# A change to a kernel

A Trainium2 kernel in raw Bass. Each change is traced through the code before it is run; then its result is given, and at the end why.

## The inputs

From the reference program:

~~~python
kernel_name = 'mk_adaln_d2_jaxref_r8_2b6df9'
~~~

The reference program's inputs, by name, type and shape:

~~~text
L0_attn_x: float32 [2, 512, 512]
L0_attn_wq: float32 [512, 4096]
L0_attn_wk: float32 [512, 1024]
L0_attn_wv: float32 [512, 1024]
L0_attn_wo: float32 [4096, 512]
L0_ffn_W: float32 [512, 512]
L0_ffn_bias: float32 [512]
L0_ffn_A: float32 [16, 16, 512]
L0_ffn_Bf: float32 [16, 512, 16]
L0_ffn_coeffs: float32 [16]
L0_ffn_scales: float32 [16]
L0_c: float32 [2, 512]
L0_wmod: float32 [512, 3072]
L1_attn_Wq_down: float32 [512, 64]
L1_attn_Wq_up: float32 [64, 512]
L1_attn_Wq_rope: float32 [512, 8192]
L1_attn_Wkv_down: float32 [512, 64]
L1_attn_Wk_up: float32 [64, 512]
L1_attn_Wv_up: float32 [64, 512]
L1_attn_Wk_rope: float32 [512, 64]
L1_attn_Wo: float32 [512, 512]
L1_ffn_base_W: float32 [512, 512]
L1_ffn_base_b: float32 [512]
L1_ffn_router_W: float32 [15, 512]
L1_ffn_router_b: float32 [15]
L1_ffn_A: float32 [8, 16, 512]
L1_ffn_B: float32 [8, 512, 16]
L1_ffn_expert_map: int32 [15]
L1_c: float32 [2, 512]
L1_wmod: float32 [512, 3072]
~~~

## The kernel

This version passes the check below. Parts that the changes do not touch are left out, as marked.

~~~python
from contextlib import ExitStack
import concourse.bass as bass
from concourse import mybir
F32 = mybir.dt.float32
F32R = mybir.dt.float32r
I32 = mybir.dt.int32
ALU = mybir.AluOpType
ACT = mybir.ActivationFunctionType
AX = mybir.AxisListType
P = 128
B, S, D = 2, 512, 512
KT = D // P
TB = S // P
NT = B * TB
# ... lines 15 to 22 left out
H1, HD1, LAT, ROPE = 128, 4, 64, 64
PAIRS = H1 // 2
UNITS = PAIRS * B
EARLY = B * (KT - 1)
TAIL = UNITS - 10
CR = 4 * HD1
SLOTS = [(0, 0), (0, 1), (1, 0), (1, 1), (0, 2), (0, 3), (1, 2), (1, 3)]
E1, R1 = 8, 16
F_PAD = 256
G_PAD = 1280
W_PAD = 720
NR = 2 * E1 - 1
SCALING = 2.0
def exists(v, n):
    return not isinstance(v, int) or 0 <= v < n
def wait(eng, sem, v):
    if not isinstance(v, int) or v > 0:
        eng.wait_ge(sem, v)
def adaln_two_layers(nc, a, out):
    x_in, out_t = (v.rearrange("b (t p) d -> p (b t) d", p=P) for v in (a["L0_attn_x"], out))
    scratch = lambda name, shape: nc.dram_tensor(name, shape, F32, kind="Internal").ap()
# ... lines 44 to 49 stand in the diff
            return lambda name, shape, dt=F32: stack.enter_context(nc.sbuf_tensor(name, shape, dt))
        sb = sbuf_in(ctx)
        sem = lambda name: ctx.enter_context(nc.semaphore(name))
        bank = [ctx.enter_context(nc.psum_tensor(f"bank{i}", [P, 512], F32)) for i in range(8)]
        x = sb("x", [P, NT, D])
        hT_hi = sb("hT_hi", [P, KT, B * S], F32R)
        hT_lo = sb("hT_lo", [P, KT, B * S], F32R)
        ident = sb("ident", [P, P])
        cT = sb("cT", [P, 2, B, KT])
        silu_e = sb("silu_e", [P, 2, B, KT])
        silu_d = sb("silu_d", [P, 2, B, KT])
        rowsum = sb("rowsum", [P, 32])
        with ExitStack() as early:
            sbe = sbuf_in(early)
# ... lines 64 to 73 left out
        l0 = ctx.enter_context(ExitStack())
        sb0 = sbuf_in(l0)
# ... lines 76 to 98 left out
        with ExitStack() as pro:
            sbp = sbuf_in(pro)
# ... lines 101 to 114 left out
        l0.close()
        gate = sb("gate", [P, 3, B, D])
        pre = ctx.enter_context(ExitStack())
        sbq = sbuf_in(pre)
        dn = sbq("dn", [P, KT, P])
        kr = sbq("kr", [P, KT, P])
        dn_hi = sbq("dn_hi", [P, KT, P], F32R)
        dn_lo = sbq("dn_lo", [P, KT, P], F32R)
        kr_hi = sbq("kr_hi", [P, KT, P], F32R)
        kr_lo = sbq("kr_lo", [P, KT, P], F32R)
        up = sbq("up", [P, D])
        vup = sbq("vup", [P, D])
        lat = sbq("lat", [P, B * S])
        with ExitStack() as rows1:
            modrow1 = sbuf_in(rows1)("modrow1", [P, 4, D])
        c_hi = sbq("c_hi", [P, 4, S], F32R)
        c_lo = sbq("c_lo", [P, 4, S], F32R)
        f0 = ctx.enter_context(ExitStack())
        sbf = sbuf_in(f0)
        sbf("f_pad", [P, F_PAD])
        fw = sbf("fw", [P, KT, D])
        fbf = sbf("fbf", [P, KT, ER0])
        fa = sbf("fa", [P, 2, D])
        fco = sbf("fco", [16, 2])
        fcw = sbf("fcw", [16, 1])
        fer = sbf("fer", [P, 2])
        expand = sbf("expand", [16, ER0])
        sbf("w_pad", [P, W_PAD])
        wm1 = sbf("wm1", [P, 3, KT, D])
        xn1 = sbf("xn1", [P, NT, D])
        full1 = sbf("full1", [P, 4, S])
        fbias = sbf("fbias", [P, D])
# ... lines 147 to 153 left out
        fg = sbf("fg", [P, 2, D])
        f0.close()
        l1 = ctx.enter_context(ExitStack())
        sb1 = sbuf_in(l1)
        sb1("l_pad", [P, F_PAD])
        k2 = sb1("k2", [P, B, 2, S], F32R)
        km = sb1("km", [P, B, 2, S], F32R)
        q2 = sb1("q2", [P, 4, 2, S], F32R)
        vp = sb1("vp", [P, 2, TB, 2, 32])
        mcol = sb1("mcol", [P, 2, 4, 32], F32R)
        wst = sb1("wst", [P, 2, KT, P])
        mrow = sb1("mrow", [P, 2, 4 * 32])
        k1 = sb1("k1", [P, B, S], F32R)
        vc = sb1("vc", [P, NT, H1 * HD1])
        q1 = sb1("q1", [P, 4, 2, S], F32R)
        pT = sb1("pT", [P, 8, S])
        wr_hi = sb1("wr_hi", [P, 2, KT, P], F32R)
        wr_lo = sb1("wr_lo", [P, 2, KT, P], F32R)
        ost = sb1("ost", [P, 2, S])
        l1.close()
        pre.close()
        f1 = ctx.enter_context(ExitStack())
        sbg = sbuf_in(f1)
        oo_hi = sbg("oo_hi", [P, KT - 1, B * S], F32R)
        oo_lo = sbg("oo_lo", [P, KT - 1, B * S], F32R)
        num0 = sbg("num0", [P, 2, S])
        dnm0 = sbg("dnm0", [P, 2, S])
        num1 = sbg("num1", [P, 2, S])
        oo3_hi = sbg("oo3_hi", [P, B * S], F32R)
# ... lines 183 to 188 stand in the diff
        sbh = sbuf_in(g1)
        xn2 = sbh("xn2", [P, NT, D])
        full2 = sbh("full2", [P, 4, S])
        lg = sbh("lg", [P, NT, NR])
        lmax = sbh("lmax", [P, NT])
        lsum = sbh("lsum", [P, NT])
        lrec = sbh("lrec", [P, NT])
        prob = sbh("prob", [P, NT, NR])
        cmpg = sbh("cmpg", [P, NT, NR, NR])
        cmpe = sbh("cmpe", [P, NT, NR, NR])
        rank = sbh("rank", [P, NT, NR])
        kept = sbh("kept", [P, NT, 16])
# ... lines 201 to 217 left out
        lb = sbh("lb", [P, KT, E1, R1])
        lbT_hi = sbh("lbT_hi", [P, D], F32R)
        lbT_lo = sbh("lbT_lo", [P, D], F32R)
        bbias = sbh("bbias", [P, D])
        rbias = sbh("rbias", [P, NR])
        emap_i = sbh("emap_i", [16, 1], I32)
        emap = sbh("emap", [16, 1])
        ecol = sbh("ecol", [16, P])
        ehot = sbh("ehot", [16, P])
        before = sbh("before", [P, NR, NR])
        g1.close()
        NORM = [(xn0, full0, 0, 0), (xn1, full1, 0, 2), (xn1, full1, 1, 0), (xn2, full2, 1, 2)]
# ... lines 230 to 236 stand in the diff
        mod_mm, mod_row, mod_used, col_ready = (sem(n) for n in ("mod_mm", "mod_row", "mod_used", "col_ready"))
        gate_step, gate_rows, gate_bc, gate_ready = (sem(n) for n in ("gate_step", "gate_rows", "gate_bc", "gate_ready"))
        ln_stats, ln_aggr, ln_eps, ln_std, ln_rstd, ln_norm, ln_trans, ln_full, ln_hi, ln_lo, ln_lo_odd = (
            sem(f"ln_{n}") for n in ("stats", "aggr", "eps", "std", "rstd", "norm", "trans", "full", "hi", "lo", "lo_odd"))
        kv_loaded, q_loaded, wo_loaded = sem("kv_loaded"), sem("q_loaded"), sem("wo_loaded")
        w_hi_done, w_split, wo_hi_done, wo_split = sem("w_hi_done"), sem("w_split"), sem("wo_hi_done"), sem("wo_split")
        proj_done, proj_free = sem("proj_done"), sem("proj_free")
        rope_sum, rope_hi, rope_split, v_hi_done = sem("rope_sum"), sem("rope_hi"), sem("rope_split"), sem("v_hi_done")
        scores0, rowmax0, masked0, exp0, rden0, probs0 = (sem(n) for n in ("scores0", "rowmax0", "masked0", "exp0", "rden0", "probs0"))
        trans0, pT_hi_done, pT_split, pv0 = sem("trans0"), sem("pT_hi_done"), sem("pT_split"), sem("pv0")
        oT_hi_done, oT_split, wo_mm, wo_gated, attn0_added = (sem(n) for n in ("oT_hi_done", "oT_split", "wo_mm", "wo_gated", "attn0_added"))
        f_loaded, f_cw, f_er_mm, f_er, f_as, fbias_loaded = (sem(n) for n in ("f_loaded", "f_cw", "f_er_mm", "f_er", "f_as", "fbias_loaded"))
        f_tr, f_trs, f_mg, f_hi, f_split = (sem(n) for n in ("f_tr", "f_trs", "f_mg", "f_hi", "f_split"))
        f_mm, f_bias, f_gated, f_added = (sem(n) for n in ("f_mm", "f_bias", "f_gated", "f_added"))
        pre_loaded, pre_hi, pre_split, lat_mm, lat_ready = (sem(n) for n in ("pre_loaded", "pre_hi", "pre_split", "lat_mm", "lat_ready"))
        kr_mm, kr_hi_done, kr_split, zeroed = sem("kr_mm"), sem("kr_hi_done"), sem("kr_split"), sem("zeroed")
        c_mm, c_hi_done, c_split, vc_mm, vc_ready = (sem(n) for n in ("c_mm", "c_hi_done", "c_split", "vc_mm", "vc_ready"))
        c_stored = [sem(f"c_stored{i}") for i in range(4)]
        wr_loaded = [sem(f"wr_loaded{i}") for i in range(2)]
        wr_hi_done, wr_split = sem("wr_hi_done"), sem("wr_split")
        qr_mm, q2_hi, q1_hi, q1_split = sem("qr_mm"), sem("q2_hi"), sem("q1_hi"), sem("q1_split")
        mc_loaded, k2c_loaded, m_loaded = ([sem(f"{n}{i}") for i in range(2)] for n in ("mc_loaded", "k2c_loaded", "m_loaded"))
        ones_set = sem("ones_set")
        max_mm, max_done, m_turned = sem("max_mm"), sem("max_done"), sem("m_turned")
        scores1, exp1, pv1, vp_ready, o_copied = (sem(n) for n in ("scores1", "exp1", "pv1", "vp_ready", "o_copied"))
        o_stored = [sem(f"o_stored{i}") for i in range(2)]
        sums_loaded = [sem(f"sums_loaded{b}") for b in range(B)]
        o_added, o_rden, o_normed, oo_hi_done, oo_split, o_last, o_last_den = (
            sem(n) for n in ("o_added", "o_rden", "o_normed", "oo_hi_done", "oo_split", "o_last", "o_last_den"))
        wo1_loaded, wo1_hi_done, wo1_split, wo1_mm, wo1_gated, attn1_added = (
            sem(n) for n in ("wo1_loaded", "wo1_hi_done", "wo1_split", "wo1_mm", "wo1_gated", "attn1_added"))
        g_loaded, g_tr, g_hi, g_lo, g_const = (sem(n) for n in ("g_loaded", "g_tr", "g_hi", "g_lo", "g_const"))
        r_part, r_copied, r_mm, r_step, r_exp, r_kept, r_ktr, r_ktc = (
            sem(n) for n in ("r_part", "r_copied", "r_mm", "r_step", "r_exp", "r_kept", "r_ktr", "r_ktc"))
        r_wmm, r_wexp, r_hmm, r_hfull, r_hhi, r_hlo = (sem(n) for n in ("r_wmm", "r_wexp", "r_hmm", "r_hfull", "r_hhi", "r_hlo"))
        g_mm, g_bias, g_gated, g_added, stored = (sem(n) for n in ("g_mm", "g_bias", "g_gated", "g_added", "stored"))
        spare = sem("spare")
# ... lines 274 to 287 left out
            return ps if i != KT + 2 else ps.rearrange("p (k n) -> p k n", k=KT)[:, :, 0:NR]
        X_ADDED = [(attn0_added, NT * HKV), (f_added, NT), (attn1_added, NT)]
        wq, wk, wv, wo = a["L0_attn_wq"], a["L0_attn_wk"], a["L0_attn_wv"], a["L0_attn_wo"]
        wq_v, wk_v, wv_v = (w.rearrange("(k p) n -> p k n", p=P) for w in (wq, wk, wv))
        wo_v = wo.rearrange("(h p) n -> p h n", p=P)
        wr_v = a["L1_attn_Wq_rope"].rearrange("(k p) n -> p k n", p=P)
        wmod_v = [a[f"L{l}_wmod"].rearrange("(p k) n -> p k n", k=KT) for l in range(2)]
        W_TILE = {"K": 0, "V": 1, "Q0": 2, "Q1": 3, "Q2": 4, "Q3": 5}
        ROPE_NO = {"K": 0, "Q0": 1, "Q1": 2, "Q2": 3, "Q3": 4}
        block = ctx.enter_context(nc.Block())
        @block.sync
        def _(sp):
# ... lines 300 to 306 stand in the diff
                sp.dma_start(WM[l][:, i % 3], wmod_v[l][:, :, c * D:(c + 1) * D]).then_inc(wm_loaded[i % 3], 16)
            def hold(semaphore, v):
                if not isinstance(v, int) or v > 0:
                    sp.wait_ge(semaphore, v)
                    sp.sem_inc(spare, 1)
            def load_kv(n):
                if exists(n, HKV):
                    hold(w_split, 6 * n)
                    sp.dma_start(st_kv[:, 0], wk_v[:, :, bass.ts(n, HD)]).then_inc(kv_loaded, 16)
                    sp.dma_start(st_kv[:, 1], wv_v[:, :, bass.ts(n, HD)]).then_inc(kv_loaded, 16)
                    sp.dma_start(st_q[:], wq_v[:, :, bass.ts(n, GQ * HD)]).then_inc(q_loaded, 16)
            def load_wo(n):
                if exists(n, HKV):
# ... lines 320 to 357 left out
                sp.dma_start(dn[:, :, w * LAT:(w + 1) * LAT], a[name].rearrange("(k p) n -> p k n", p=P)).then_inc(pre_loaded, 16)
            for w in range(2):
                sp.dma_start(kr[:, :, w * ROPE:(w + 1) * ROPE],
                             a["L1_attn_Wk_rope"].rearrange("(k p) n -> p k n", p=P)).then_inc(pre_loaded, 16)
            sp.dma_start(up[0:LAT], a["L1_attn_Wq_up"]).then_inc(pre_loaded, 16)
            sp.dma_start(up[LAT:P], a["L1_attn_Wk_up"]).then_inc(pre_loaded, 16)
            sp.dma_start(vup[LAT:P], a["L1_attn_Wv_up"]).then_inc(pre_loaded, 16)
            def load_rope_weights(p, par):
                if exists(p, PAIRS):
                    hold(wr_split, p - 1)
                    sp.dma_start(wst[:, par], wr_v[:, :, bass.ts(p, P)]).then_inc(wr_loaded[par], 16)
# ... lines 369 to 374 stand in the diff
                        i = 2 * b + w
                        sp.wait_ge(c_split, 4 * m + i + 1)
                        for g, src in enumerate((c_hi, c_lo)):
                            sp.dma_start(halves[g, 32 * m:32 * m + 32], src[:, i].bitcast(F32)).then_inc(c_stored[i], 16)
            def rows(h):
                return slice(ROPE, ROPE + CR) if h == 0 else slice(0, CR)
            def key_rows(v):
                return v.rearrange("o g c s -> (g c) o s").broadcast_to([2 * HD1, 2, S])
            def query_rows(v):
                return v.rearrange("o c g s -> o (c g) s").broadcast_to([2, 2 * HD1, S])
            def maxrow(h):
                return ROPE + CR if h == 0 else CR
            def period(u, k):
                v, vb = u + 1, (k + 1) % 2
                if exists(v, UNITS):
# ... lines 390 to 394 left out
                if exists(v, UNITS):
# ... lines 396 to 405 left out
                if exists(v, UNITS):
                    vb = (k + 1) % 2
                    hold(o_copied, v + 1)
# ... lines 409 to 414 left out
                if exists(v, UNITS):
# ... lines 416 to 420 left out
            def pairs(u, k, ahead):
                if isinstance(u, int):
# ... lines 423 to 428 left out
            for i in range(4):
                sp.wait_ge(c_stored[i], 32)
# ... lines 431 to 439 left out
            for i in range(4):
                sp.wait_ge(c_stored[i], 32 * KT)
# ... lines 442 to 445 left out
            def load_sums(n):
                b, m = n % 2, n // 2
                for par in range(2):
                    for dst, r in zip(SUMS[b], (0, HD1)):
                        sp.dma_start(dst[:, par], o_d[b, 32 * m:32 * m + 32, par, r:r + HD1]).then_inc(sums_loaded[b], 16)
# ... lines 451 to 460 left out
            for u in range(TAIL, UNITS + 1):
                n = u - TAIL
                if n < EARLY:
                    wait(sp, oo_split, n - 1)
                    load_sums(n)
                if u == UNITS:
                    load_last_sums(0)
                period(u, u % 4)
                if u == UNITS - 5:
                    sp.wait_ge(wr_split, PAIRS)
                    load_wo1((0, 1))
                if u == UNITS - 3:
# ... lines 473 to 478 stand in the diff
            sp.dma_start(rw[0:NR], a["L1_ffn_router_W"]).then_inc(g_loaded, 16)
            for k in range(KT):
                sp.dma_start(lb[:, k], a["L1_ffn_B"].rearrange("e (k p) r -> k p e r", p=P)[k]).then_inc(g_loaded, 16)
            for dst, name in ((bbias, "L1_ffn_base_b"), (rbias, "L1_ffn_router_b")):
                sp.dma_start(dst[:], a[name].rearrange("(o n) -> o n", o=1).partition_broadcast(P)
                             .rearrange("p o n -> p (o n)")).then_inc(g_loaded, 16)
            sp.dma_start(emap_i[0:NR], a["L1_ffn_expert_map"].rearrange("(e o) -> e o", o=1)).then_inc(g_loaded, 16)
            sp.dma_start(ecol[:], a["expert_of_column"]).then_inc(g_loaded, 16)
            sp.dma_start(before[:].rearrange("p n m -> p (n m)"),
                         a["entry_before"].rearrange("n m -> (n m)").rearrange("(o k) -> o k", o=1).partition_broadcast(P)
                         .rearrange("p o n -> p (o n)")).then_inc(g_loaded, 16)
# ... lines 490 to 494 left out
        def _(pool):
# ... lines 496 to 530 left out
            def kv_head(n, last):
                for b in range(B):
                    half = 2 * n + b
                    if not (isinstance(n, int) and n == 0 and b == 0):
# ... lines 535 to 560 left out
            for t in range(NT):
                pool.wait_ge(f_gated, t + 1)
                pool.tensor_tensor(x[:, t], x[:, t], fg[:, t % 2], ALU.add).then_inc(f_added, 1)
# ... lines 564 to 574 left out
            pool.memset(vp[:], 0.0).then_inc(zeroed, 1)
# ... lines 576 to 579 left out
            pool.memset(vp[:, :, :, :, HD1:2 * HD1], 1.0).then_inc(zeroed, 1)
            def split_rope_weights(p, par):
                if exists(p, PAIRS):
# ... lines 583 to 609 left out
                        .then_inc(wo1_split, 1)
            sums_add(0)
            for n in range(EARLY):
                if n in (1, 3):
                    split_rope_weights(PAIRS - 2 + n // 2, n // 2)
                sums_times(n)
                if n + 1 < EARLY:
                    sums_add(n + 1)
                sums_low(n)
            wo1_low((0, 1))
            wo1_low((2, 3))
            for b in range(B):
# ... lines 622 to 627 stand in the diff
            for b in range(B):
                norm(3, b)
            for t in range(NT):
                pool.wait_ge(g_gated, t + 1)
                pool.tensor_tensor(x[:, t], x[:, t], gg[:, t % 2], ALU.add).then_inc(g_added, 1)
        @block.scalar
        def _(act):
            act.wait_ge(cond_loaded, 32)
            act.activation(silu_e[:], cT[:], ACT.Exp, scale=-1.0).then_inc(silu_exp, 1)
            def mod_rows(l, chunks):
                for c in chunks:
                    i = 6 * l + c
# ... lines 640 to 651 left out
            def norm(ph, b):
# ... lines 653 to 655 left out
                for j in range(KT * b, KT * b + KT):
# ... lines 657 to 659 left out
                    act.activation(full[:, j % 4], norm_bank(ph, j)[:], ACT.Identity, bias=modc[:, l, v, k, b:b + 1],
                                   scale=modc[:, l, v + 1, k, b:b + 1]).then_inc(ln_full, 1)
# ... lines 662 to 674 left out
            def exps(slot, qb):
# ... lines 676 to 678 left out
                for h in range(GQ):
                    e = act.activation(probs[:, i, h, c], probs[:, i, h, c], ACT.Exp, bias=nmax[:, i, h:h + 1], scale=1.0,
                                       accum_out=den[:, i, h:h + 1])
                e.then_inc(exp0, 1)
            def weights_high(slot, qb):
                act.wait_ge(trans0, slot + 1)
                for kb in range(1 if qb == 0 else 0, 2):
                    e = act.activation(pT_hi[:, kb], bank[2 + kb][:], ACT.Copy)
                e.then_inc(pT_hi_done, 1)
            def kv_head(n, last):
                for b in range(B):
# ... lines 690 to 693 left out
                    if isinstance(n, int) and n == 0 and b == 0:
# ... lines 695 to 762 left out
            for b in range(B):
                act.wait_ge(kr_mm, b + 1)
                act.activation(k1[:, b], bank[6 + b][:], ACT.Copy)
                act.activation(km[0:ROPE, b, 0], bank[6 + b][0:ROPE], ACT.Copy)
                act.activation(km[ROPE:P, b, 1], bank[6 + b][ROPE:P], ACT.Copy).then_inc(kr_hi_done, 1)
            def content_high(m):
                for i in range(4):
                    act.wait_ge(c_mm, 4 * m + i + 1)
                    wait(act, c_stored[i], 32 * m)
                    act.activation(c_hi[:, i], bank[i][:], ACT.Copy).then_inc(c_hi_done, 1)
            content_high(0)
            for t in range(NT):
# ... lines 775 to 780 stand in the diff
                    act.activation(q2[0:ROPE, k % 4, 0], bank[6][0:ROPE], ACT.Copy)
                    act.activation(q2[ROPE:P, k % 4, 1], bank[6][ROPE:P], ACT.Copy).then_inc(q2_hi, 1)
            def q_high_again(z, k):
                if exists(z, UNITS):
                    act.wait_ge(q2_hi, z + 1)
                    act.activation(q1[0:ROPE, k % 4, 0], q2[0:ROPE, k % 4, 0], ACT.Copy)
                    act.activation(q1[ROPE:P, k % 4, 1], q2[ROPE:P, k % 4, 1], ACT.Copy).then_inc(q1_hi, 1)
            def period(u, k, pair):
                q_high(u + 2, k + 2)
                if isinstance(u, int) and 0 < u + 3 < KT:
                    content_high(u + 3)
# ... lines 792 to 806 stand in the diff
                for k in range(2, 6):
                    period(4 * g + k, k, lambda n, k=k: 2 * g + (k + n) // 2)
            def sums_high(n):
                b, m = n % 2, n // 2
                at = slice(b * S, (b + 1) * S)
                act.wait_ge(o_normed, n + 1)
                src = SUMS[b][0][:, 0]
                dst = oo_hi[:, m, at] if m < KT - 1 else oo3_hi[:, at]
                act.activation(dst, src, ACT.Copy).then_inc(oo_hi_done, 1)
            def wo1_high(ks):
                act.wait_ge(qr_mm, UNITS)
                act.wait_ge(wo1_loaded, 16 * (ks[-1] + 1))
                for k in ks:
                    act.activation(wo1_hi[:, k], wst[:, k % 2].rearrange("p k n -> p (k n)"), ACT.Copy).then_inc(wo1_hi_done, 1)
            for u in range(TAIL, UNITS + 1):
# ... lines 822 to 824 left out
                if u == UNITS - 3:
                    wo1_high((0, 1))
                if u == UNITS - 2:
# ... lines 828 to 844 left out
            act.activation(prob[:], lg[:], ACT.Exp).then_inc(r_exp, 1)
# ... lines 846 to 848 left out
            for b in range(B):
                act.wait_ge(r_wmm, b + 1)
                act.activation(wexp[:, b * S:(b + 1) * S], bank[(4, 7)[b]][:], ACT.Copy, scale=SCALING).then_inc(r_wexp, 1)
# ... lines 852 to 855 left out
        def _(dve):
# ... lines 857 to 870 left out
            def clamp_gates(l):
                src, sign, g = gate_sums(l), GSIGN[l][0:2 * 32], GROWS[l]
                dve.wait_ge(mod_used, 6 * l + 6)
                dve.tensor_scalar(sign, src, 0.0, 2.0, ALU.is_ge, ALU.mult).then_inc(gate_step, 1)
                dve.wait_ge(gate_step, 3 * l + 1)
                dve.tensor_scalar(sign, sign, -1.0, None, ALU.add).then_inc(gate_step, 1)
                dve.wait_ge(gate_step, 3 * l + 2)
                dve.tensor_tensor(g[:], src, sign, ALU.mult).then_inc(gate_step, 1)
                dve.wait_ge(gate_step, 3 * l + 3)
                dve.scalar_tensor_tensor(g[:], g[:], 0.25, sign, ALU.max, ALU.mult).then_inc(gate_rows, 1)
            def norm_stats(ph, b, part=range(TB)):
# ... lines 882 to 888 stand in the diff
                    dve.bn_stats(stats[:, t], x[:, t]).then_inc(ln_stats, 1)
                if TB - 1 not in part:
                    return
                for t in tiles:
                    dve.wait_ge(ln_stats, NT * ph + t + 1)
                    dve.bn_aggr(mean_var[:, t], stats[:, t]).then_inc(ln_aggr, 1)
                dve.wait_ge(ln_aggr, NT * ph + TB * (b + 1))
                at = slice(TB * b, TB * b + TB)
                dve.tensor_scalar(var_eps[:, at], mean_var[:, at, 1], EPS, None, ALU.add).then_inc(ln_eps, 1)
            def norm_rows(ph, b):
                at = slice(TB * b, TB * b + TB)
# ... lines 900 to 914 left out
            def split_weights(n, tiles):
                for m in tiles:
# ... lines 917 to 921 left out
                    if not isinstance(n, int) or n > 0:
# ... lines 923 to 925 left out
            def split_wo(n):
                dve.wait_ge(wo_loaded, 16 * n + 16)
                wait(dve, wo_mm, 8 * n)
                dve.tensor_copy(wo_hi[:], st_wo[:]).then_inc(wo_hi_done, 1)
            def evacuate(half, name, b):
# ... lines 931 to 942 left out
                wait(dve, rope_split, 5 * half + ROPE_NO[name] - 1)
# ... lines 944 to 946 left out
            def mask(slot, qb):
# ... lines 948 to 950 left out
                dve.sem_inc(spare, 1)
                for h in range(GQ):
                    ps = bank[h // 2][:, (h % 2) * 2 * P:(h % 2 + 1) * 2 * P]
                    e = dve.tensor_tensor_reduce(probs[:, i, h, c], ps[:, c], window[:, c], float(HD) ** -0.5, -3e38, ALU.add, ALU.max,
# ... lines 955 to 967 left out
            def weights_low(slot, qb):
                dve.wait_ge(pT_hi_done, slot + 1)
                for kb in range(1 if qb == 0 else 0, 2):
                    e = dve.tensor_tensor(pT_lo[:, kb], bank[2 + kb][:], pT_hi[:, kb].bitcast(F32), ALU.subtract)
# ... lines 972 to 976 left out
            def gate_attention(slot, b):
                dve.wait_ge(wo_mm, slot + 1)
                if isinstance(slot, int) and slot == 0:
                    dve.wait_ge(gate_ready, 1)
                wait(dve, attn0_added, slot)
                dve.tensor_tensor(gated[:], bank[5][:], gate_a0[:, b], ALU.mult).then_inc(wo_gated, 1)
            def kv_head(n, last):
                for b in range(B):
                    half, slot, nb = 2 * n + b, 8 * n + 4 * b, 1 - b
                    more = not (last and b == 1)
                    if not (isinstance(n, int) and n == 0 and b == 0):
# ... lines 988 to 1078 left out
            for t in range(NT):
# ... lines 1080 to 1084 left out
                wait(dve, f_added, t - 1)
# ... lines 1086 to 1096 left out
            def split_rope_weights(p, par, use):
                if exists(p, PAIRS):
                    dve.wait_ge(wr_loaded[par], 16 * use + 16)
                    wait(dve, qr_mm, 2 * p - 2)
# ... lines 1101 to 1103 left out
            for b in range(B):
                dve.wait_ge(kr_hi_done, b + 1)
                dve.tensor_tensor(k2[0:ROPE, b, 0], bank[6 + b][0:ROPE], k1[0:ROPE, b].bitcast(F32), ALU.subtract)
                dve.tensor_tensor(k2[ROPE:P, b, 1], bank[6 + b][ROPE:P], k1[ROPE:P, b].bitcast(F32), ALU.subtract).then_inc(kr_split, 1)
            def content_low(m):
                for i in range(4):
                    dve.wait_ge(c_hi_done, 4 * m + i + 1)
                    dve.tensor_tensor(c_lo[:, i], bank[i][:], c_hi[:, i].bitcast(F32), ALU.subtract).then_inc(c_split, 1)
            content_low(0)
            dve.wait_ge(vc_ready, NT)
            def q_low(z, k):
                if exists(z, UNITS):
                    dve.wait_ge(q2_hi, z + 1)
                    dve.tensor_tensor(q1[ROPE:P, k % 4, 0], bank[6][0:ROPE], q2[0:ROPE, k % 4, 0].bitcast(F32), ALU.subtract)
                    dve.tensor_tensor(q1[0:ROPE, k % 4, 1], bank[6][ROPE:P], q2[ROPE:P, k % 4, 1].bitcast(F32), ALU.subtract)\
                       .then_inc(q1_split, 1)
            def sums_reciprocal(n, part):
                if exists(n, EARLY):
# ... lines 1122 to 1126 left out
            def maxima(w, k, use, n=-1):
                if exists(w, UNITS):
                    wait(dve, m_loaded[k % 2], 32 * use)
                    for i in range(8):
                        dve.wait_ge(max_mm, 8 * w + i + 1)
                        dve.tensor_reduce(mcol[:, k % 2, i % 4, i // 4:i // 4 + 1], bank[4 + i % 2][:], AX.X, ALU.max, negate=True)\
                           .then_inc(max_done, 1)
                        if i in (1, 3):
                            sums_reciprocal(n - 1, slice((i + 3) * S // 8, (i + 5) * S // 8))
                        if i in (6, 7):
                            sums_reciprocal(n, slice((i - 6) * S // 4, (i - 5) * S // 4))
                    dve.wait_ge(max_done, 8 * w + 8)
# ... lines 1139 to 1145 stand in the diff
            def period(u, k, pair, quad, n=-1):
                q_low(u + 2, k + 2)
                if isinstance(u, int) and 0 < u + 3 < KT:
# ... lines 1149 to 1156 stand in the diff
                for k in range(2, 6):
                    period(4 * g + k, k, lambda n, k=k: 2 * g + (k + n) // 2, lambda n, k=k: g + (k + n) // 4)
            for u in range(TAIL, UNITS):
                period(u, u % 4, lambda n, u=u: (u + n) // 2, lambda n, u=u: (u + n) // 4, u - TAIL)
            def last_sums(b):
                o, d = SUMS[b]
                dve.wait_ge(sums_loaded[b], 64 * KT)
                dve.tensor_tensor(d[:, 0], d[:, 0], d[:, 1], ALU.add).then_inc(o_last_den, 1)
                dve.wait_ge(o_last_den, b + 1)
                dve.reciprocal(d[:, 1], d[:, 0]).then_inc(o_rden, 1)
                dve.wait_ge(o_rden, EARLY + b + 1)
                dve.wait_ge(o_last, b + 1)
# ... lines 1169 to 1178 left out
            dve.wait_ge(o_copied, UNITS)
# ... lines 1180 to 1184 left out
            def gate_attention1(t):
                dve.wait_ge(wo1_mm, t + 1)
                wait(dve, attn1_added, t - 1)
# ... lines 1188 to 1238 left out
            chain(dve.tensor_scalar(rank[:], rank[:], float(E1), None, ALU.is_lt))
# ... lines 1240 to 1248 left out
            for t in range(NT):
# ... lines 1250 to 1252 left out
                wait(dve, g_added, t - 1)
                dve.tensor_tensor(gg[:, t % 2], gu[:, t % 2], gate[:, 2, t // TB], ALU.mult).then_inc(g_gated, 1)
        @block.tensor
        def _(pe):
# ... lines 1257 to 1264 left out
            def mod(l, c):
                i = 6 * l + c
                pe.wait_ge(wm_loaded[i % 3], 16 * (i // 3 + 1))
                wait(pe, mod_row, i - 1)
# ... lines 1269 to 1304 left out
            def project(half, name, b, n):
                e = TURNS * half + TURN[name]
                ps = bank[6 + (b + TURN[name]) % 2]
                wait(pe, proj_free, e - 1)
# ... lines 1309 to 1318 left out
            def scores(slot, half, b, qb):
                if qb == 0:
                    pe.wait_ge(rope_split, 5 * half + 5)
                wait(pe, masked0, slot)
                c = slice(P, 2 * P) if qb == 0 else slice(0, 2 * P)
                keys = slice(0, P) if qb == 0 else slice((qb - 1) * P, (qb + 1) * P)
                for h in range(GQ):
                    q = slice(qb * P, (qb + 1) * P)
                    ps = bank[h // 2][:, (h % 2) * 2 * P:(h % 2 + 1) * 2 * P]
                    mm3(ps[:, c], [(qT_hi[b][:, h, q], qT_lo[b][:, h, q], kT_hi[:, b, keys], kT_lo[:, b, keys])],
                        scores0 if h == GQ - 1 else None)
            def transposes(slot, qb):
                pe.wait_ge(probs0, slot + 1)
                wait(pe, pT_split, slot)
                for kb in range(1 if qb == 0 else 0, 2):
                    for h in range(GQ):
                        e = pe.transpose(bank[2 + kb][:, h * P:(h + 1) * P], probs[:, qb % 2, h, kb * P:(kb + 1) * P], ident[:])
                e.then_inc(trans0, 1)
            def sum_values(slot, half, b, qb):
# ... lines 1338 to 1340 left out
                wait(pe, oT_split, slot)
                mm3(bank[4][:], [(v_hi[:, b, qb - 1 + kb], v_lo[:, b, qb - 1 + kb], pT_hi[:, kb], pT_lo[:, kb])
                                 for kb in range(1 if qb == 0 else 0, 2)], pv0)
            def project_out(slot, n):
                pe.wait_ge(oT_split, slot + 1)
                pe.wait_ge(wo_split, n + 1)
                wait(pe, wo_gated, slot)
                mm3(bank[5][:], [(oT_hi[:, h], oT_lo[:, h], wo_hi[:, h], wo_lo[:, h]) for h in range(GQ)], wo_mm)
            def kv_head(n, last):
                for b in range(B):
# ... lines 1351 to 1353 left out
                    scores(slot + 1, half, b, 1)
                    if more:
                        project(half + 1, "Q0", nb, n + b)
                    if isinstance(n, int) and n == 0 and b == 0:
# ... lines 1358 to 1363 left out
                    scores(slot + 2, half, b, 2)
# ... lines 1365 to 1371 left out
                    scores(slot + 3, half, b, 3)
# ... lines 1373 to 1380 left out
                    if more:
                        scores(slot + 4, half + 1, nb, 0)
# ... lines 1383 to 1399 left out
            scores(0, 0, 0, 0)
# ... lines 1401 to 1445 left out
            def ffn(t):
                wait(pe, f_bias, t - 3)
# ... lines 1448 to 1477 left out
            def content(m):
                for b in range(B):
                    for w in range(2):
                        i = 2 * b + w
                        rows = slice(LAT * w, LAT * w + LAT)
                        wait(pe, c_split, 4 * (m - 1) + i + 1 if m else 0)
# ... lines 1484 to 1487 left out
            for t in range(NT):
                wait(pe, vc_ready, t - 1)
# ... lines 1490 to 1492 left out
            def rope_queries(z, k, pair, ks, first, last):
                if exists(z, UNITS):
                    b = k % 2
                    par = (k % 4) // 2
                    if first:
                        wait(pe, q1_split, z)
                        pe.wait_ge(wr_split, pair + 1)
                    at = slice(b * S, (b + 1) * S)
                    for kk in ks:
                        pe.matmul(bank[6][:], wr_hi[:, par, kk], hT_hi[:, kk, at], start=(kk == 0), stop=False)
                        pe.matmul(bank[6][:], wr_hi[:, par, kk], hT_lo[:, kk, at], start=False, stop=False)
                        e = pe.matmul(bank[6][:], wr_lo[:, par, kk], hT_hi[:, kk, at], start=False, stop=(kk == KT - 1))
                    if last:
                        e.then_inc(qr_mm, 1)
            def max_scores(w, k, i, use):
                if exists(w, UNITS):
                    h, b = i // 4, k % 2
                    if i == 0:
                        pe.wait_ge(q2_hi, w + 1)
                        pe.wait_ge(mc_loaded[b], 64 * use + 64)
                    wait(pe, max_done, 8 * w + i - 1)
                    pe.matmul(bank[4 + i % 2][:], q2[:, k % 4, h, i % 4:S:4], km[:, b, h], start=True, stop=True).then_inc(max_mm, 1)
            def scores1_slot(u, k, s, use):
                if exists(u, UNITS):
                    h, kb = SLOTS[s]
                    if s == 0:
                        pe.wait_ge(q1_hi, u + 1)
                        pe.wait_ge(q1_split, u + 1)
                        pe.wait_ge(m_loaded[k % 2], 32 * use + 32)
                        pe.wait_ge(k2c_loaded[k % 2], 32 * use + 32)
                    pe.wait_ge(exp1, 8 * u + s + 1)
# ... lines 1524 to 1564 stand in the diff
                    content(u + 4)
                if u == -1:
                    pe.wait_ge(c_split, 4 * KT)
                    pe.wait_ge(ones_set, 64)
            with pe.Fori(1, TAIL // 4) as g:
                for k in range(2, 6):
                    period(4 * g + k, k, lambda n, k=k: 2 * g + (k + n) // 2)
            for u in range(TAIL, UNITS + 1):
                period(u, u % 4, lambda n, u=u: (u + n) // 2)
            pe.wait_ge(o_copied, UNITS)
            pe.wait_ge(wo1_split, KT)
            pe.wait_ge(oo_split, 6)
# ... lines 1577 to 1700 left out
~~~

## The check

Each version is built for the chip and then run in the instruction-level simulator with its race detector on. The run must end, and the outputs must be finite and agree with the reference within bounds. A version can fail by a data race, a semaphore race, a deadlock, NaN or inf, wrong values, a read of memory that it has not written, or a refusal by the build. The simulator fills memory that was never written with NaN and refuses most reads of bytes that still belong to an earlier tile.

## Change 1, to the kernel above

~~~diff
--- before.py
+++ after.py
@@ -44,6 +44,7 @@
     qc_d = scratch("qc_d", (B, H1, HD1, 2, S))
     kc_d = scratch("kc_d", (B, H1, 2, HD1, S))
     o_d = scratch("o_d", (B, H1, 2, 8, S))
+    x_d = scratch("x_d", (P, NT, D))
     ctx = ExitStack()
     with ctx:
         def sbuf_in(stack):
@@ -183,6 +184,7 @@
         oo3_lo = sbg("oo3_lo", [P, B * S], F32R)
         og = sbg("og", [P, 2, D])
         f1.close()
+        PT = (x, pT)
         wo1_hi, wo1_lo = hT_hi[:, :, 0:D], hT_hi[:, :, D:2 * D]
         SUMS = ((num0, dnm0), (num1, dnm1))
         g1 = ctx.enter_context(ExitStack())
@@ -230,7 +232,7 @@
         WM, MODROW, ROW_SLOT = (wm0, wm1), (modrow0, modrow1), (0, 1, 2, 0, 1, 3)
         GROWS, GSIGN = (grows0, grows1), (gated, gsign1)
         GATE_CHUNKS = (2, 5)
-        x_loaded = [sem(f"x_loaded{b}") for b in range(B)]
+        x_moved = [sem(f"x_moved{b}") for b in range(B)]
         ident_loaded, cond_loaded, rope_loaded = (sem(n) for n in ("ident_loaded", "cond_loaded", "rope_loaded"))
         silu_zeroed, silu_exp, silu_step = sem("silu_zeroed"), sem("silu_exp"), sem("silu_step")
         wm_loaded = [sem(f"wm_loaded{i}") for i in range(3)]
@@ -300,7 +302,7 @@
             sp.dma_start(cT[:, 0], a["L0_c"].rearrange("b (p k) -> p b k", k=KT)).then_inc(cond_loaded, 16)
             sp.dma_start(cT[:, 1], a["L1_c"].rearrange("b (p k) -> p b k", k=KT)).then_inc(cond_loaded, 16)
             for t in range(NT):
-                sp.dma_start(x[:, t], x_in[:, t]).then_inc(x_loaded[t // TB], 16)
+                sp.dma_start(x[:, t], x_in[:, t]).then_inc(x_moved[t // TB], 16)
             def load_wmod(l, c):
                 i = 6 * l + c
                 wait(sp, mod_mm, i - 2)
@@ -369,6 +371,9 @@
             sp.wait_ge(mod_mm, 12)
             load_rope_weights(0, 0)
             load_rope_weights(1, 1)
+            sp.wait_ge(f_added, NT)
+            for t in range(NT):
+                sp.dma_start(x_d[:, t], x[:, t]).then_inc(x_moved[0], 16)
             def store_content(m):
                 for b in range(B):
                     for w, halves in enumerate((qc_d[b].rearrange("h c g s -> g h c s"), kc_d[b].rearrange("h g c s -> g h c s"))):
@@ -473,6 +478,9 @@
                     sp.wait_ge(wo1_split, 2)
                     load_wo1((2, 3))
             load_last_sums(1)
+            sp.wait_ge(pv1, UNITS - 1)
+            for t in range(NT):
+                sp.dma_start(x[:, t], x_d[:, t]).then_inc(x_moved[1], 16)
             sp.wait_ge(o_copied, UNITS)
             sp.dma_start(bw[:], a["L1_ffn_base_W"].rearrange("(k p) d -> p k d", p=P)).then_inc(g_loaded, 16)
             sp.dma_start(la[:], a["L1_ffn_A"].rearrange("e r d -> (e r) d")).then_inc(g_loaded, 16)
@@ -622,6 +630,7 @@
                 pool.wait_ge(sums_loaded[b], 64 * KT)
                 o = SUMS[b][0]
                 pool.tensor_tensor(o[:, 0], o[:, 0], o[:, 1], ALU.add).then_inc(o_last, 1)
+            pool.wait_ge(x_moved[1], 16 * TB + 16 * NT)
             for t in range(NT):
                 pool.wait_ge(wo1_gated, t + 1)
                 pool.tensor_tensor(x[:, t], x[:, t], og[:, t % 2], ALU.add).then_inc(attn1_added, 1)
@@ -775,6 +784,7 @@
                 act.wait_ge(vc_mm, t + 1)
                 act.activation(vc[:, t], bank[4 + t % 2][:], ACT.Copy).then_inc(vc_ready, 1)
             act.sem_inc(exp1, 4)
+            act.wait_ge(x_moved[0], 16 * TB + 16 * NT)
             def q_high(z, k):
                 if exists(z, UNITS):
                     act.wait_ge(qr_mm, z + 1)
@@ -792,15 +802,15 @@
                 for s in range(8):
                     if s == 6:
                         q_high_again(u + 2, k + 2)
-                    if s == 2:
+                    if s == 3:
                         if exists(u - 1, UNITS):
-                            act.wait_ge(pv1, 2 * u + 1)
+                            act.wait_ge(pv1, u)
                             wait(act, o_stored[(k + 1) % 2], 64 * pair(-1))
                             act.activation(ost[:, (k + 1) % 2], bank[7][:], ACT.Copy).then_inc(o_copied, 1)
                     if exists(u, UNITS):
                         act.wait_ge(scores1, 8 * u + s + 1)
-                        wait(act, pv1, 2 * u + s // 4)
-                        act.activation(pT[:, s], bank[s % 4][:], ACT.Exp, scale=float((HD1 + ROPE) ** -0.5)).then_inc(exp1, 1)
+                        wait(act, pv1, u - 1)
+                        act.activation(PT[k % 2][:, s], bank[s % 4][:], ACT.Exp, scale=float((HD1 + ROPE) ** -0.5)).then_inc(exp1, 1)
             for u in range(-3, 6):
                 period(u, u % 4, lambda n, u=u: (u + n) // 2)
             with act.Fori(1, TAIL // 4) as g:
@@ -882,7 +892,7 @@
                 tiles = range(TB * b, TB * b + TB)
                 for t in (TB * b + i for i in part):
                     if ph == 0:
-                        dve.wait_ge(x_loaded[b], 16 * TB)
+                        dve.wait_ge(x_moved[b], 16 * TB)
                     else:
                         added, count = X_ADDED[ph - 1]
                         dve.wait_ge(added, count - NT + t + 1)
@@ -1139,7 +1149,7 @@
                     dve.transpose(mrow[:, k % 2].rearrange("p (r i) -> p i r", i=4), mcol[:, k % 2].bitcast(F32)).then_inc(m_turned, 1)
             def values(v, k, pair):
                 if exists(v, UNITS):
-                    wait(dve, pv1, 2 * v - 1)
+                    wait(dve, pv1, v - 1)
                     dve.tensor_copy(vp[:, k % 2, :, :, 0:HD1],
                                     vc[:, TB * (k % 2):TB * (k % 2) + TB, bass.ds(pair * 8, 8)]
                                     .rearrange("p t (h d) -> p t h d", h=2)).then_inc(vp_ready, 1)
@@ -1149,8 +1159,8 @@
                     content_low(u + 3)
                 if k % 2 == 0:
                     split_rope_weights(pair(4), (k // 2) % 2, quad(4))
+                maxima(u + 2, k + 2, pair(2), n)
                 values(u + 1, k + 1, pair(1))
-                maxima(u + 2, k + 2, pair(2), n)
             for u in range(-3, 6):
                 period(u, u % 4, lambda n, u=u: (u + n) // 2, lambda n, u=u: (u + n) // 4)
             with dve.Fori(1, TAIL // 4) as g:
@@ -1524,41 +1534,44 @@
                     t = slice(kb * P, (kb + 1) * P)
                     pe.matmul(bank[s % 4][:], k1[:, k % 2, t], q1[:, k % 4, h], start=True, stop=False)
                     pe.matmul(bank[s % 4][:], k2[:, k % 2, h, t], q2[:, k % 4, h], start=False, stop=True).then_inc(scores1, 1)
-            def sum_slots(u, k, c):
-                if exists(u, UNITS):
-                    pe.wait_ge(exp1, 8 * u + 4 * c + 8)
-                    if c == 0:
-                        pe.wait_ge(vp_ready, u + 1)
-                        wait(pe, o_copied, u)
-                    for s in range(4 * c, 4 * c + 4):
+            def sum_unit(w, k):
+                if exists(w, UNITS):
+                    pe.wait_ge(exp1, 8 * w + 12)
+                    pe.wait_ge(vp_ready, w + 1)
+                    wait(pe, o_copied, w)
+                    for s in range(8):
                         h, kb = SLOTS[s]
                         j = 2 * h + kb % 2
-                        e = pe.matmul(bank[7][32 * j:32 * j + 32, :], vp[:, k % 2, kb, h], pT[:, s], start=(c == 0), stop=(c == 1))
+                        e = pe.matmul(bank[7][32 * j:32 * j + 32, :], vp[:, k % 2, kb, h], PT[k % 2][:, s], start=(s < 4), stop=(s >= 4))
                     e.then_inc(pv1, 1)
-            pe.sem_inc(pv1, 1)
             def period(u, k, pair):
-                scores1_slot(u, k, 0, pair(0))
-                scores1_slot(u, k, 1, pair(0))
-                sum_slots(u - 1, k - 1, 1)
-                scores1_slot(u, k, 2, pair(0))
-                max_scores(u + 2, k + 2, 0, pair(2))
-                scores1_slot(u, k, 3, pair(0))
-                max_scores(u + 2, k + 2, 1, pair(2))
-                scores1_slot(u, k, 4, pair(0))
-                rope_queries(u + 3, k + 3, pair(3), [0], True, False)
-                max_scores(u + 2, k + 2, 2, pair(2))
-                scores1_slot(u, k, 5, pair(0))
-                rope_queries(u + 3, k + 3, pair(3), [1], False, False)
-                max_scores(u + 2, k + 2, 3, pair(2))
-                sum_slots(u, k, 0)
-                max_scores(u + 2, k + 2, 4, pair(2))
-                scores1_slot(u, k, 6, pair(0))
-                rope_queries(u + 3, k + 3, pair(3), [2], False, False)
-                max_scores(u + 2, k + 2, 5, pair(2))
-                scores1_slot(u, k, 7, pair(0))
-                max_scores(u + 2, k + 2, 6, pair(2))
-                rope_queries(u + 3, k + 3, pair(3), [3], False, True)
-                max_scores(u + 2, k + 2, 7, pair(2))
+                def scores(s):
+                    scores1_slot(u, k, s, pair(0))
+                def maximum(i):
+                    max_scores(u + 2, k + 2, i, pair(2))
+                def queries(kk):
+                    rope_queries(u + 3, k + 3, pair(3), [kk], kk == 0, kk == KT - 1)
+                scores(0)
+                scores(1)
+                queries(0)
+                maximum(0)
+                scores(2)
+                maximum(1)
+                sum_unit(u - 1, k - 1)
+                scores(3)
+                maximum(2)
+                scores(4)
+                queries(1)
+                maximum(3)
+                scores(5)
+                maximum(4)
+                queries(2)
+                scores(6)
+                maximum(5)
+                scores(7)
+                maximum(6)
+                queries(3)
+                maximum(7)
             for u in range(-3, 6):
                 period(u, u % 4, lambda n, u=u: (u + n) // 2)
                 if u < 0:
~~~

### Trace

1. Hunks in order.
- `x_d` is a new Internal DRAM tensor, (128, 8, 512) fp32.
- `PT = (x, pT)` is a pair chosen by unit parity.
- `x_loaded` becomes `x_moved`, in its declaration, the initial loads and the DVE wait.
- SP stores x to `x_d` after `f_added` 8, incrementing `x_moved[0]`. It reloads x after `pv1` 127, incrementing `x_moved[1]`.
- Pool waits on `x_moved[1]` before adding into x. ScalarE waits on `x_moved[0]` before its attention periods.
- ScalarE copies bank 7 at s == 3, with new `pv1` counts, and exp writes go to `PT[k % 2]`.
- DVE `values` gets a new `pv1` count and runs after `maxima`.
- PE: `sum_slots` becomes `sum_unit`, the initial `pv1` increment goes, and the period is reordered.

2. Shapes and operands. With B=2, S=512, TB=4, NT=8, x is [128, 8, 512] fp32 and pT is [128, 8, 512] fp32. `x[:, s]` therefore has the same shape and dtype as `pT[:, s]`, for the ScalarE output and for the moving operand beside fp32 `vp`. x is allocated in `ctx` before any inner scope opens, so no scoped tensor lies over it. The DMAs are SBUF to DRAM and back, without a cast.

3. Counts of `x_moved`. The initial loads give 4 × 16 = 64 on each semaphore. The store adds 8 × 16 = 128 to index 0, the reload adds 128 to index 1. Both late waits are `16 * TB + 16 * NT` = 192, the full total. Could the second batch satisfy DVE's wait for 64? The store follows `sp.wait_ge(f_added, NT)`, and the reload comes later still; the FFN depends on the first norm's statistics, so DVE is past that wait by then. The Trainium skill's DMA page warns that in-flight DMAs sharing a semaphore make intermediate values meaningless. Here each wait takes the full sum of everything that can be in flight.

4. Does SP's new wait on `f_added` block something the FFN needs? It stands after `sp.wait_ge(mod_mm, 12)`, so all modulation chunks have been consumed. The next printed SP work is content stores, which wait for `c_split`, hence for layer-1 hT, which follows the FFN additions. Pool's f_added loop needs `f_gated`, not a content store. The FFN weight loads are in omitted lines, before this point if they are on SP. No printed cycle appears.

5. Who still reads x when unit 0's exp writes it? The store: ScalarE waits for 192. The third norm: `bn_stats` and the row normalisation feed transposes, `ln_full`, hT, and then `vc_mm` for all eight tiles, which ScalarE awaited just before. Both batches' reads of x are therefore ordered ahead of the write.

6. `pv1` numbering. `pe.sem_inc(pv1, 1)` is gone and each unit increments once, so after unit w it is w + 1. The exp of unit u waits `pv1 >= u - 1`, meaning units through u-2, the last users of that parity, are summed. Units 0 and 1 need no wait. Unit 2 waits 1 (unit 0 done), unit 127 waits 126 (unit 125 done). The parity buffers are safe.

7. `values(v)` waits `pv1 >= v - 1`: units through v-2 are done, the previous readers of `vp[:, v % 2]`. For v=2 that is 1, for v=127 it is 126. The constants agree.

8. `exp1` starts at 4. After all eight slots of unit w it is 8w + 12, exactly what `sum_unit` awaits. `scores1_slot` awaits 8u+s+1, which is the exp of the slot four earlier in the same bank. For unit 0 slot 4 that is 5, slot 0's exp. Scores banks 0 to 3 stay guarded.

9. Bank 7. `sum_unit(w)` waits `o_copied >= w`, so units through w-1 have been copied out. SLOTS gives j = 0,1,2,3 for s=0..3 and again 0,1,2,3 for s=4..7. `start=(s < 4)` opens each 32-partition quadrant once; the Trainium skill's PSUM page says the clear covers only the written quadrants. The second four then accumulate once each. ScalarE copies only after `pv1 >= u` in period u, which is unit u-1 complete.

10. Can PE and ScalarE lock in period u? PE issues scores 0, 1, 2, then `sum_unit(u-1)`, which needs exp slot 7 of u-1 (ScalarE period u-1), `vp_ready >= u` and `o_copied >= u-1`. The copy of unit u-2 sits in ScalarE period u-1 and needs the sum in PE period u-1. ScalarE in period u runs exps 0, 1, 2, whose scores precede the sum, then the copy. PE's scores 3 needs `exp1` 8u+4, already met by the previous unit; scores 4 needs slot 0. Order holds.

11. `queries(0)` moved forward to just after scores 1. It waits `q1_split >= u+3`, which comes from `q_low(u+2)` at the start of DVE period u. That needs `q_high(u+2)` at the start of ScalarE period u, which needs `qr_mm` u+3, made in PE period u-1. DVE must first leave period u-1: `maxima(u+1)` needs PE's maxima of period u-1, and `values(u)` needs `pv1 >= u-1`, also from PE period u-1. The weight split for pair (u+3)//2 is in DVE period u-1 or u-2, ahead of maxima. Bank 6 is refilled only after both its readers.

12. `maxima` before `values`: could PE starve for vp? In period u DVE stays in `maxima(u+2)` until PE issues all eight. PE's sum there needs `values(u-1)`, done in DVE period u-2. Closed by `vp_ready >= w + 1`. In the prologue, `values(0)` now follows `maxima(1)` in period -1, while its first reader is PE period 1. `content_low(3)` in DVE period 0 comes after that, and PE's `c_split` 16 wait at u=-1 needs no unit-0 score, so it drains.

13. Loops. TAIL=118, Fori(1, 29), u = 4g+k runs 6..117, and parity of u equals parity of k. For k=0, k-1 = -1 and -1 % 2 = 1, correct for the odd previous unit. Period 128 on PE sums unit 127, and ScalarE copies it at `pv1` 128.

14. Reload. `pv1 >= 127` means unit 126, the last even unit, has been read out of x; the PSUM and tensor-engine pages say matmuls complete in program order. Unit 127 uses pT. The `x_d` writes completed before ScalarE passed `x_moved[0]`, and that reaches SP through `exp1` and `pv1`. Pool adds only at 192, and DVE statistics follow `attn1_added`. pT's last read is still unit 127, and the large late loads still wait `o_copied` 128.

15. Omitted SP period lines contain holds that cannot be read. Each PE period still contains the same scores, maxima and queries, with queries 3 ahead of maximum 7, so orders across periods are unchanged.

16. Weighing: no fault follows from the printed lines. The riskiest new access is exp writing x for even units while it is the spilled residual. It is closed by `act.wait_ge(x_moved[0], 16 * TB + 16 * NT)` at the start and by `sp.wait_ge(pv1, UNITS - 1)` with the pool wait at the end. The forecast is a pass, with residual doubt only in the omitted holds.

Verdict before the run: it passes the check (chance of passing: 87 in 100).

### Result

The version passed the check. It also gave the right result on a Trainium2 chip.

## Why change 1 passed

A near version failed with a data race:

~~~text
RaceCondition: Single-core race (core 0)
READ(pT_odd) without proper synchronization with prior op WRITE(num0) that updates sums_loaded0 to 16, but this READ only waited on sums_loaded0 >= 0. The prior op is SDMA packets on HWDGE queue of SP (qSPDynamicHW) engines 0,1,2,3,4,5,6,7,8,9,10,11,12,13,14,15 (#1605 on engine 0).
Prior Instruction I-658 :  SP DMACopy wait:S[o_stored1]>=3072 out=[dt.float32@num0_set:[[1024, 128], [1, 1], [1, 512]]] in=[dt.float32@o_d_set:[[8192, 32], [512, 4], [1, 512]]] queue=qSPDynamicHW mode=Copy oob_is_err=True cce_op=AluOpType.bypass single_packet=False ant_dge_precooked=False  update:S[sums_loaded0]+=16
[cut]
~~~

From that version to this one (the hunks that bear on the fault; 6 others are left out):

~~~diff
--- before.py
+++ after.py
@@ -45,4 +45,5 @@
     kc_d = scratch("kc_d", (B, H1, 2, HD1, S))
     o_d = scratch("o_d", (B, H1, 2, 8, S))
+    x_d = scratch("x_d", (P, NT, D))
     ctx = ExitStack()
     with ctx:
@@ -128,9 +129,6 @@
         with ExitStack() as rows1:
             modrow1 = sbuf_in(rows1)("modrow1", [P, 4, D])
-        with ExitStack() as contents:
-            sbc = sbuf_in(contents)
-            c_hi = sbc("c_hi", [P, 4, S], F32R)
-            c_lo = sbc("c_lo", [P, 4, S], F32R)
-        pT_odd = sbq("pT_odd", [P, 8, S])
+        c_hi = sbq("c_hi", [P, 4, S], F32R)
+        c_lo = sbq("c_lo", [P, 4, S], F32R)
         f0 = ctx.enter_context(ExitStack())
         sbf = sbuf_in(f0)
@@ -170,5 +168,5 @@
         vc = sb1("vc", [P, NT, H1 * HD1])
         q1 = sb1("q1", [P, 4, 2, S], F32R)
-        pT_even = sb1("pT_even", [P, 8, S])
+        pT = sb1("pT", [P, 8, S])
         wr_hi = sb1("wr_hi", [P, 2, KT, P], F32R)
         wr_lo = sb1("wr_lo", [P, 2, KT, P], F32R)
@@ -187,5 +185,5 @@
         og = sbg("og", [P, 2, D])
         f1.close()
-        PT = (pT_even, pT_odd)
+        PT = (x, pT)
         wo1_hi, wo1_lo = hT_hi[:, :, 0:D], hT_hi[:, :, D:2 * D]
         SUMS = ((num0, dnm0), (num1, dnm1))
@@ -374,4 +372,7 @@
             load_rope_weights(0, 0)
             load_rope_weights(1, 1)
+            sp.wait_ge(f_added, NT)
+            for t in range(NT):
+                sp.dma_start(x_d[:, t], x[:, t]).then_inc(x_moved[0], 16)
             def store_content(m):
                 for b in range(B):
@@ -478,4 +479,7 @@
                     load_wo1((2, 3))
             load_last_sums(1)
+            sp.wait_ge(pv1, UNITS - 1)
+            for t in range(NT):
+                sp.dma_start(x[:, t], x_d[:, t]).then_inc(x_moved[1], 16)
             sp.wait_ge(o_copied, UNITS)
             sp.dma_start(bw[:], a["L1_ffn_base_W"].rearrange("(k p) d -> p k d", p=P)).then_inc(g_loaded, 16)
@@ -627,4 +631,5 @@
                 o = SUMS[b][0]
                 pool.tensor_tensor(o[:, 0], o[:, 0], o[:, 1], ALU.add).then_inc(o_last, 1)
+            pool.wait_ge(x_moved[1], 16 * TB + 16 * NT)
             for t in range(NT):
                 pool.wait_ge(wo1_gated, t + 1)
@@ -780,4 +785,5 @@
                 act.activation(vc[:, t], bank[4 + t % 2][:], ACT.Copy).then_inc(vc_ready, 1)
             act.sem_inc(exp1, 4)
+            act.wait_ge(x_moved[0], 16 * TB + 16 * NT)
             def q_high(z, k):
                 if exists(z, UNITS):
~~~

The change needs a second 16384-byte probability buffer per partition that nothing else writes until the last unit that uses it has been summed. `PT = (x, pT)` supplies it. `x` is allocated in `ctx` itself before any inner scope opens, so no scoped tensor shares its bytes. Its residual is saved in `x_d`.

The borrowing holds at both ends. ScalarE's `act.wait_ge(x_moved[0], 16 * TB + 16 * NT)` is 64 + 128 = 192, so all eight stores are done before an exp writes x. `sp.wait_ge(pv1, UNITS - 1)` is 127, so even unit 126 is summed before the reload. Pool waits for 192 on `x_moved[1]` before adding.

The near version put `pT_odd` in `pre`, which closes before `f1` reuses its space. From the printed sizes, without padding and counted from the common start of `pre` and `f1`, `pT_odd` covers bytes 20480 to 36864 and `num0` 24576 to 28672. `load_sums` begins at unit TAIL = 118, while odd units still used `pT_odd`. The message names that pair: the DMA write of `num0` against a read of `pT_odd` that waited on `sums_loaded0 >= 0`. The reader is not printed; likely it is PE's summing matmul. In this version `c_hi` and `c_lo` hold those bytes, and SP waits `c_stored` for `32 * KT` before the tail loop. `pT` lies in `l1`, from about byte 115712, above `f1`'s printed 49152. The deciding rule, that closed scopes reuse bytes, comes from the code and the message.

The trace in hindsight. The forecast was right. Steps 2, 5, 6 and 14 decided it: x is unscoped, its earlier readers are finished, the parity counts hold, and the reload follows unit 126. Steps 4 and 5 rested partly on left-out lines for layer 1's norm and the content path, and step 15 on left-out SP holds; the pass settles those doubts for the simulator, and the chip run gave the right result. The trace did not place `pT` against the `f1` tensors loaded during the tail, the overlap that broke the near version, although step 2 made that test for x.

To carry over. When a double buffer is added in nested allocation scopes, compare its byte range and last reader with every tensor that later reuses the closed scope. When it borrows a live tensor, check the full save count before the first overwrite and the last reader before the reload.
